# A change to a kernel

A Trainium2 kernel in raw Bass. Each change is traced through the code before it is run; then its result is given, and at the end why.

## The inputs

The reference program's inputs, by name, type and shape:

~~~text
x: float32 [1, 128, 512]
ctx_2048: float32 [1, 12544, 512]
L0_xattn_q_w: float32 [512, 512]
L0_xattn_q_b: float32 [512]
L0_xattn_k_w: float32 [512, 512]
L0_xattn_k_b: float32 [512]
L0_xattn_v_w: float32 [512, 512]
L0_xattn_v_b: float32 [512]
L0_xattn_k_img_w: float32 [512, 512]
L0_xattn_k_img_b: float32 [512]
L0_xattn_v_img_w: float32 [512, 512]
L0_xattn_v_img_b: float32 [512]
L0_xattn_o_w: float32 [512, 512]
L0_xattn_o_b: float32 [512]
L0_xattn_norm_q_w: float32 [512]
L0_xattn_norm_k_w: float32 [512]
L0_xattn_norm_k_img_w: float32 [512]
L0_attn_wq_codes: float32 [512, 2048]
L0_attn_wq_scales: float32 [16, 2048]
L0_attn_bq: float32 [2048]
L0_attn_wk_codes: float32 [512, 2048]
L0_attn_wk_scales: float32 [16, 2048]
L0_attn_bk: float32 [2048]
L0_attn_wv_codes: float32 [512, 2048]
L0_attn_wv_scales: float32 [16, 2048]
L0_attn_bv: float32 [2048]
L0_attn_wo_codes: float32 [2048, 512]
L0_attn_wo_scales: float32 [64, 512]
L0_attn_bo: float32 [512]
L0_ffn_gate_w: float32 [32, 512]
L0_ffn_gate_bias: float32 [32]
L0_ffn_w1: float32 [32, 512, 256]
L0_ffn_w2: float32 [32, 256, 512]
L0_ffn_w3: float32 [32, 512, 256]
L0_ffn_shared_gate: float32 [512, 512]
L0_ffn_shared_up: float32 [512, 512]
L0_ffn_shared_down: float32 [512, 512]
~~~

## The kernel

This version passes the check below. Parts that the changes do not touch are left out, as marked.

~~~python
import concourse.bass as bass
from concourse import mybir
from contextlib import ExitStack
F32 = mybir.dt.float32
F32R = mybir.dt.float32r
ALU = mybir.AluOpType
ACT = mybir.ActivationFunctionType
AX = mybir.AxisListType
P = 128
D = 512
DC = D // P
NH, HD = 16, 32
HC = P // HD
NK = 12544
IMG = 257
GK = 512
GT = GK // P
TXT0 = IMG - 1
NG = 1 + (NK - TXT0) // GK
assert TXT0 + (NG - 1) * GK == NK and IMG <= GK
SH, SD = 16, 128
SF = SH * SD
HB = 4
NB = SH // HB
QB = 32
NE, NF = 32, 256
NGRP, TOPG, TOPK = 4, 2, 4
GE = NE // NGRP
FS = 512
RSCALE = 2.0
BIG = 3.0e38
LN_EPS, RMS_EPS = 1e-5, 1e-6
class Event:
    def __init__(self, sem, per=0, by=1):
        self.sem, self.per, self.by, self.n = sem, per, by, 0
    def done(self, ins):
        ins.then_inc(self.sem, self.by)
        self.n += 1
        return self.n
    def part(self, ins):
        ins.then_inc(self.sem, 16)
    def wait(self, eng, rnd, n):
        eng.wait_ge(self.sem, (rnd * self.per + n) * self.by)
def program(nc, t, out):
    ctx = ExitStack()
    with ctx:
        base = (nc.sbuf_base + 31) // 32 * 32
        KB = 1024
        ctx.enter_context(nc.sbuf_tensor("arena", [P, 207 * KB // 4 + 128], F32))
        def sb(name, off, shape, dt=F32):
            return nc.alloc_sbuf_tensor_at(name, shape, dt, offset=base + off)
        def event(name, per=0, by=1):
            return Event(ctx.enter_context(nc.semaphore(name)), per, by)
        W_NAMES = ["k_img", "v_img", "k", "v"]
        RAW_AT, W_AT = (0, 8, 136, 176), (64, 80, 0, 16)
        w_hi = [sb(f"w_hi_{n}", W_AT[i] * KB, [P, DC, D], F32R) for i, n in enumerate(W_NAMES)]
        w_lo = [sb(f"w_lo_{n}", (W_AT[i] + 8) * KB, [P, DC, D], F32R) for i, n in enumerate(W_NAMES)]
# ... lines 58 to 60 left out
        NST = 3
# ... lines 62 to 69 left out
        NP = 4
# ... lines 71 to 96 left out
        qf, qn = [ot_sb, sb("q_text", 204 * KB, [P, D])], sb("q_normed", 200 * KB, [P, D])
        p_tail = sb("p_tail", 176 * KB, [P, NP, GK])[:, :, IMG:]
        QKV = "qvk"
        codes = {n: sb(f"codes_{n}", off * KB, [P, DC, SF]) for n, off in (("q", 0), ("v", 64), ("k", 32))}
        codes_o = sb("codes_o", 96 * KB, [P, SH, D])
        NRING = 3
# ... lines 103 to 109 left out
        sp, spt, sot = sq, sk, skt
        bo_row = sb("bo_row", 192 * KB, [P, D])
        x1 = sb("x1", 194 * KB, [P, D])
        yn, ynt = sb("yn", 198 * KB, [P, D]), sb("ynt", 200 * KB, [P, D])
        s_max, s_nb, s_sum, s_rec = (small[:, i:i + SH] for i in (0, 16, 32, 48))
        NR = 8
        SLOT_AT = (72, 84, 24, 36, 48, 60, 144, 156)
        w13 = [sb(f"w13_{i}", SLOT_AT[i] * KB, [P, DC, 2 * NF]) for i in range(NR)]
        w2 = [sb(f"w2_{i}", (SLOT_AT[i] + 8) * KB, [P, NF // P, D]) for i in range(NR)]
        sh_w = [sb(f"shared_{n}", 8 * i * KB, [P, DC, FS]) for i, n in enumerate(["gate", "up", "down"])]
        cmp_a = sb("cmp_a", 128 * KB, [P, NE, NE])
        cmp_b = sb("cmp_b", 132 * KB, [P, NE, NE])
        gate_w = sb("gate_w", 196 * KB, [P, DC, NE])
        gate_b = sb("gate_b", 196 * KB + 512, [P, NE])
        earlier = sb("earlier", 202 * KB, [P, NE, NE])
        rt = sb("router", 168 * KB, [P, 16, NE])
        sh_e, sh_a = sb("sh_e", 170 * KB, [P, FS]), sb("sh_a", 172 * KB, [P, FS])
        sh_h, sh_ht = sb("sh_h", 174 * KB, [P, FS]), sb("sh_ht", 176 * KB, [P, FS])
        m_e = [sb(f"m_e{i}", (178 + i) * KB, [P, NF]) for i in range(2)]
        m_h = [sb(f"m_h{i}", (180 + i) * KB, [P, NF]) for i in range(2)]
        m_ht = [sb(f"m_ht{i}", (182 + i) * KB, [P, NF]) for i in range(2)]
        g_col = sb("g_col", 184 * KB, [P, NR])
        x2 = sb("x2", 186 * KB, [P, D])
        x3, x3t = sb("x3", 188 * KB, [P, D]), sb("x3t", 190 * KB, [P, D])
        y_out = sb("y_out", 200 * KB, [P, D])
        score, sc, tmp, sel, gw, rank = (rt[:, i, :] for i in range(6))
        top8 = rt[:, 8, :].rearrange("p (g e) -> p g e", g=NGRP)
        gs, gmask, grank = (rt[:, 9 + i, 0:NGRP] for i in range(3))
        wsum, wrec = rt[:, 14, 0:1], rt[:, 15, 0:1]
        ps = [ctx.enter_context(nc.psum_tensor(f"ps{i}", [P, 512], F32)) for i in range(8)]
        ps_a, ps_t, ps_pt, ps_o = ps[0:2], ps[2], (ps[3], ps[7]), ps[4]
        ps_s = ps[5:7]
        NS = len(ps_s)
# ... lines 143 to 150 left out
        e_qh, e_qt, e_qst, e_qlo = event("q_scaled"), event("q_transposed"), event("q_stacked"), event("q_low_stacked")
# ... lines 152 to 159 left out
        HALVES = 2
# ... lines 161 to 173 left out
        e_ring = [event(f"ring_loaded{i}", by=16 * P // QB) for i in range(NRING)]
        e_bo, e_deq = event("bo_loaded", by=16), event("dequantised")
        e_deqp = event("dequantised_qv")
        e_ln, e_lnt, e_lntc = event("normed"), event("normed_t"), event("normed_t_stored")
# ... lines 178 to 181 left out
        e_so, e_soc = event("self_out"), event("self_out_stored")
        e_sf, e_x2 = event("self_final"), event("x_after_self")
        e_shw, e_gate = event("shared_loaded", by=16), event("gate_loaded", by=16)
        e_ew = [event(f"expert_loaded{i}", 1, 48) for i in range(NR)]
        e_lg, e_lge, e_gw = event("logits"), event("logits_exp"), event("gate_weights")
        e_tri = event("earlier_made")
        e_sg, e_sge, e_shh, e_sht, e_shtc = (event(n) for n in ("shared_h", "shared_exp", "shared_hidden",
                                                               "shared_t", "shared_t_stored"))
        e_h, e_he, e_hid, e_ht, e_htc, e_y = (event(n, NR) for n in ("expert_h", "expert_exp", "expert_hidden",
                                                                    "expert_t", "expert_t_stored", "expert_y"))
        e_gc = event("gate_columns", 1)
        e_m1, e_m2, e_m3 = (event(n, NR) for n in ("expert_exp_plus1", "expert_sigmoid", "expert_gate"))
        e_yd, e_fin = event("y_done"), event("finished")
        ps_pj, ps_tr, ps_sc = ps[0:2], ps[2:4], ps[4:8]
        ps_lg, ps_sg, ps_su, ps_y, ps_h, ps_ht = ps[0], ps[1], ps[3], ps[4], ps[5:7], (ps[7], ps[2])
        def rows_of(ap):
            return ap.partition_broadcast(P)
        cxt = t["ctx_t"].rearrange("(c p) k -> p c k", p=P)
        def wview(ap):
            return ap.rearrange("(c p) o -> p c o", p=P)
        def steps(eng, step, peeled=0):
            step(eng, 0, 0)
            step(eng, 1, 1)
            step(eng, 2, 0)
            rounds = (NG - 3) // 2 - peeled
            with eng.Fori(0, rounds) as i:
                step(eng, i * 2 + 3, 1, loop=True)
                step(eng, i * 2 + 4, 0, loop=True)
            for s in range(3 + 2 * rounds, NG + 2):
                step(eng, s, s % 2)
        def parts(s, loop):
            return (loop or s < NG), (loop or 1 <= s <= NG), (loop or s >= 2)
        def mask(s, loop):
            if not loop and s == 1:
                return 0, IMG
            if not loop and s == 2:
                return 1, GK
            return 0, GK
        N_POOL = 2 + 2 + 1 + 1 + 2 + 4
        block = ctx.enter_context(nc.Block())
        def scales(n, c):
            return (QKV + "o").index(n) * DC + c
        def ring_free(eng, item):
            old = item - NRING
            if old >= 2 * DC:
                e_deq.wait(eng, 0, old - 2 * DC + 1)
            elif old >= 0:
                e_deqp.wait(eng, 0, old + 1)
        def ring_loaded(eng, item):
            e_ring[item % NRING].wait(eng, 0, item // NRING + 1)
            return ring[item % NRING]
        def dequantise(eng, n, c, done):
            e_codes[n].wait(eng, 0, 1)
            scale = ring_loaded(eng, scales(n, c))[:, :]
            part = codes_o[:, c * HB:(c + 1) * HB, :] if n == "o" else codes[n][:, c, :]
            if n == "o":
                scale = scale.rearrange("p (c f) -> p c f", c=HB)
            done.done(eng.tensor_tensor(part, part, scale, ALU.mult))
        @block.sync
        def _(eng):
            e_x.done(eng.dma_start(x_sb[:, :], t["x"]))
            def load_weight(i):
                e_w[i].done(eng.dma_start(stage[i][:, :, :], wview(t[W_NAMES[i] + "_wt"])))
            load_weight(0)
            def load(g):
                if isinstance(g, int) and g == 0:
                    src = cxt[:, :, 0:GK]
                elif isinstance(g, int):
                    src = cxt[:, :, TXT0 + (g - 1) * GK:TXT0 + g * GK]
                else:
                    src = cxt[:, :, bass.ds(g * GK + (TXT0 - GK), GK)]
                e_cx.done(eng.dma_start(cx[:, :, :], src))
# ... lines 254 to 261 left out
            load_weight(3)
            def step(eng, s, par, loop=False):
                if not loop and s >= NG:
                    return
                if loop or s < NG - 1:
                    e_clo.wait(eng, s, GT)
                    load(s + 1)
                if not loop and s == 1:
                    e_qlo.wait(eng, 0, 2 * HC)
                    for i, n in enumerate(["o_b", "v_b", "v_img_b"]):
                        e_orows.done(eng.dma_start(o_rows[:, i, :], rows_of(t[n])))
                    e_vp.wait(eng, 0, GT)
                for half in range(HALVES):
                    e_klo.wait(eng, s, (half + 1) * GT // HALVES)
                    if half == 0 and (loop or s >= 2):
                        e_qk.wait(eng, s - 2, NH)
                    keys = slice(half * GK // HALVES, (half + 1) * GK // HALVES)
                    for r, part in enumerate((kt_hi, kt_lo, kt_hi)):
                        for j in range(HC):
                            e_stk.part(eng.dma_start(stk[par][r * HD:(r + 1) * HD, j::HC, keys].bitcast(F32),
                                                     part[j * HD:(j + 1) * HD, :, keys].bitcast(F32)))
                if not loop and s == 1:
                    e_qk.wait(eng, 0, NH)
                    e_wo.done(eng.dma_start(wo[:, :, :], wview(t["o_wt"])))
            steps(eng, step, peeled=1)
            blocks = range(P // QB)
            def load_codes(n):
                e_codes[n].done(eng.dma_start((codes_o if n == "o" else codes[n])[:, :, :],
                                              t[f"w{n}_codes"].rearrange("(c p) f -> p c f", p=P)))
# ... lines 291 to 301 left out
            def load_bias(n):
                e_bias[n].done(eng.dma_start(qkv[n][:, :], rows_of(t["b" + n])))
# ... lines 304 to 331 left out
            def load_expert(e, i):
                one = slice(e, e + 1) if isinstance(e, int) else bass.ds(e, 1)
                for half, n in enumerate(("w1", "w3")):
                    e_ew[i].part(eng.dma_start(w13[i][:, :, half * NF:(half + 1) * NF],
                                               t[n][one, :, :].rearrange("o (c p) f -> p (o c) f", p=P)))
                e_ew[i].part(eng.dma_start(w2[i][:, :, :], t["w2"][one, :, :].rearrange("o (c p) f -> p (o c) f", p=P)))
            for i in range(NR):
# ... lines 339 to 342 left out
                else:
                    e_deq.wait(eng, 0, DC + NB)
                load_expert(i, i)
            with eng.Fori(0, NE // NR - 1) as k:
# ... lines 347 to 353 left out
        def _(eng):
# ... lines 355 to 367 left out
            def rsqrt(dst, src, eps):
                eng.tensor_tensor(r_t, src, eps, ALU.add).then_inc(e_pool.sem, 1)
                n_pool[0] += 1
                e_pool.wait(eng, 0, n_pool[0])
                e_rs.done(eng.tensor_tensor(dst, r_t, minus_half, ALU.pow))
# ... lines 373 to 375 left out
            def key_norm(s, j):
                e_sq.wait(eng, s, j + 1)
                e_rt.done(eng.tensor_tensor(k_t[:, j:j + 1], k_ss[:, j:j + 1], rms_eps, ALU.add))
                e_rt.wait(eng, s, j + 1)
                e_r.done(eng.tensor_tensor(k_r[:, j:j + 1], k_t[:, j:j + 1], minus_half, ALU.pow))
            def step(eng, s, par, loop=False):
                proj, _, _ = parts(s, loop)
                if not proj:
                    return
                e_cx.wait(eng, s, 1)
                for j in range(GT):
                    part = slice(j * P, (j + 1) * P)
                    if loop or s > 0:
                        e_vp.wait(eng, s, j + 1 - GT)
                    e_chi.done(eng.tensor_tensor(cx_hi[:, :, part], cx[:, :, part],
                                                 one_col.unsqueeze(2).broadcast_to((P, DC, P)), ALU.mult))
                    e_chi.wait(eng, s, j + 1)
                    e_clo.done(eng.tensor_tensor(cx_lo[:, :, part], cx[:, :, part], cx_hi[:, :, part].bitcast(F32),
                                                 ALU.subtract))
                if not loop and s == 1:
                    e_wlo.wait(eng, 0, 4)
                    e_pz.done(eng.memset(p_tail, 0.0))
                for j in range(GT):
                    key_norm(s, j)
                if not loop and s == 0:
                    e_qsq.wait(eng, 0, 1)
                    rsqrt(q_r, q_ss, rms_eps)
            steps(eng, step)
            for c in range(DC):
                dequantise(eng, "q", c, e_deqp)
            dequantise(eng, "v", 0, e_deqp)
            e_var.wait(eng, 0, 2)
            rsqrt(rstd, mv[:, 1:2], ln_eps)
            for c in range(1, DC):
                dequantise(eng, "v", c, e_deqp)
            e_x1.wait(eng, 0, 1)
            eng.memset(earlier[:, :, :], 1.0).then_inc(e_pool.sem, 1)
            n_pool[0] += 1
            e_pool.wait(eng, 0, n_pool[0])
            e_tri.done(eng.affine_select(out=earlier[:, :, :], in_=earlier[:, :, :], compare_op=ALU.is_gt, fill=0.0,
                                         base=0, pattern=[[1, NE], [-1, NE]], channel_multiplier=0))
            e_var.wait(eng, 0, 3)
            rsqrt(rstd, mv[:, 1:2], ln_eps)
        @block.scalar
        def _(eng):
            copy, exp, square = ACT.Copy, ACT.Exp, ACT.Square
            def split_weight(i):
                e_w[i].wait(eng, 0, 1)
                e_whi.done(eng.activation(w_hi[i][:, :, :], stage[i][:, :, :], copy))
            e_lnxt.wait(eng, 0, 1)
            e_lnxc.done(eng.activation(ln_xt[:, :], ps_o[:, :], copy))
            split_weight(0)
            split_weight(1)
            e_pool.wait(eng, 0, N_POOL)
            def stack_queries(i):
                e_qt.wait(eng, 0, i + 1)
                for j in range(HC):
                    head = ps_pt[i][j * HD:(j + 1) * HD, :].rearrange("p (c q) -> p c q", c=DC)
                    for r in range(2):
                        e_qst.done(eng.activation(q_st[i][r * HD:(r + 1) * HD, j::HC, :], head, copy))
            def prepare(h):
                if h == 8:
                    e_qb.wait(eng, 0, 1)
                    e_qsq.done(eng.activation(q_sq[:, :], qf[0][:, :], square, scale=D ** -0.5, accum_out=q_ss))
                if h == 10:
                    e_wlo.wait(eng, 0, 2)
                    split_weight(2)
                if h in (11, 13):
                    stack_queries((h - 11) // 2)
                if h == 14:
                    e_qp.wait(eng, 0, 1)
                    split_weight(3)
            def step(eng, s, par, loop=False):
                proj, score, end = parts(s, loop)
                g = s - 1
                lo, hi = mask(s, loop)
                for h in range(NH):
                    j = h // 2 - 1
                    if proj and h % 2 == 0 and 0 <= j < GT:
                        e_kb.wait(eng, s, j + 1)
                        if loop or s > 0 or j >= 2:
                            e_kt.wait(eng, s, j + 1 - 2)
                        e_sq.done(eng.activation(kn[j % 2][:, :], kb[j % 2][:, :], square, scale=D ** -0.5,
                                                 accum_out=k_ss[:, j:j + 1]))
                    if score:
                        e_nm.wait(eng, g, h + 1)
                        if loop or g > 0 or h >= NP:
                            e_pt.wait(eng, g, h + 1 - NP)
                        if not loop and s == 1 and h == 0:
                            e_wlo.wait(eng, 0, 4)
                        pb = p_sb[h % NP]
                        if not loop and s == 2:
                            e_mask.done(eng.activation(pb[:, 0:1], zero_col, copy))
                        e_exp.done(eng.activation(pb[:, lo:hi], ps_s[h % NS][:, lo:hi], exp,
                                                  bias=nm[1 - par][:, h:h + 1], accum_out=ls[1 - par][:, h:h + 1]))
                    if end and h == 3:
                        e_pv.wait(eng, s - 2, NH)
                        if loop or s > 2:
                            e_ot.wait(eng, s - 2, 0)
                        e_oc.done(eng.activation(ot_sb[:, :], ps_o[:, :], copy))
                    if proj and h % 2 == 0 and 0 <= j < GT:
                        e_r.wait(eng, s, j + 1)
                        e_kn.done(eng.activation(kn[j % 2][:, :], kb[j % 2][:, :], copy, scale=k_r[:, j:j + 1]))
                    j = h // 2 - 2
                    if proj and h % 2 == 0 and 0 <= j < GT:
                        e_kt.wait(eng, s, j + 1)
                        e_khi.done(eng.activation(kt_hi[:, :, j * P:(j + 1) * P],
                                                  ps_t[:, :].rearrange("p (c k) -> p c k", c=DC), copy))
                    j = h // 2 - GT
                    if proj and h % 2 == 1 and j >= 0:
                        e_vp.wait(eng, s, j + 1)
                        if loop or s >= 2:
                            e_pv.wait(eng, s - 2, NH)
                        if not loop and s == 1 and j == 0:
                            e_wlo.wait(eng, 0, 3)
                        e_v.done(eng.activation(v_sb[par][:, j, :], ps_a[j % 2][:, :], copy))
                    if not loop and s == 0:
                        prepare(h)
                if score:
                    e_dm.wait(eng, g, 1)
                    if loop or g > 0:
                        e_osc.wait(eng, g, 0)
                    e_al.done(eng.activation(al, dm, exp))
            steps(eng, step)
            e_at.wait(eng, 0, 1)
            e_atc.done(eng.activation(xnt[:, :], ps_t[:, :], copy))
            e_lnt.wait(eng, 0, 1)
            e_lntc.done(eng.activation(ynt[:, :], ps_t[:, :], copy))
            for i, dst in enumerate((sqt, skt)):
                for b in range(NB):
                    e_tr.wait(eng, 0, NB * i + b + 1)
                    e_trc.done(eng.activation(dst[:, b * 512:(b + 1) * 512], ps_tr[b % 2][:, :], copy))
            for b in range(NB):
                e_smax.wait(eng, 0, b + 1)
# ... lines 510 to 512 left out
                                               bias=s_nb[:, h:h + 1], scale=SD ** -0.5, accum_out=s_sum[:, h:h + 1]))
            for b in range(NB):
                e_spt.wait(eng, 0, b + 1)
                e_sptc.done(eng.activation(spt[:, b * 512:(b + 1) * 512], ps_tr[b % 2][:, :], copy))
                if b:
                    e_so.wait(eng, 0, b)
                    e_soc.done(eng.activation(sot[:, (b - 1) * 512:b * 512], ps_sc[b - 1][:, :], copy))
            e_so.wait(eng, 0, NB)
            e_soc.done(eng.activation(sot[:, (NB - 1) * 512:], ps_sc[NB - 1][:, :], copy))
            e_lnt.wait(eng, 0, 2)
            e_lntc.done(eng.activation(x3t[:, :], ps_t[:, :], copy))
            e_lg.wait(eng, 0, 1)
            e_lge.done(eng.activation(score, ps_lg[:, 0:NE], exp, scale=-1.0))
            e_sg.wait(eng, 0, 2)
            e_sge.done(eng.activation(sh_e[:, :], ps_sg[:, :], exp, scale=-1.0))
            e_sht.wait(eng, 0, 1)
            e_shtc.done(eng.activation(sh_ht[:, :], ps_t[:, :], copy))
            with eng.Fori(0, NE // NR) as k:
                for i in range(NR):
                    e_h.wait(eng, k, i + 1)
                    e_he.done(eng.activation(m_e[i % 2][:, :], ps_h[i % 2][:, 0:NF], exp, scale=-1.0))
                    e_ht.wait(eng, k, i + 1)
                    e_htc.done(eng.activation(m_ht[i % 2][:, :], ps_ht[i % 2][:, 0:NF], copy))
        @block.vector
        def _(eng):
            def chain(ins):
                n = e_dve.done(ins)
                e_dve.wait(eng, 0, n)
                return n
            n_rsqrt = iter((1, 3, 4))
            def layernorm(dst, src, done=None):
                chain(eng.bn_stats(stats, src))
                e_var.done(eng.bn_aggr(mv, stats))
                e_rs.wait(eng, 0, next(n_rsqrt))
                last = eng.tensor_scalar(dst, src, mv[:, 0:1], rstd, ALU.subtract, ALU.mult)
                return chain(last) if done is None else done.done(last)
            def split_weight(i):
                e_whi.wait(eng, 0, i + 1)
                e_wlo.done(eng.tensor_tensor(w_lo[i][:, :, :], stage[i][:, :, :], w_hi[i][:, :, :].bitcast(F32),
                                             ALU.subtract))
            e_x.wait(eng, 0, 1)
            layernorm(ln_x[:, :], x_sb[:, :], e_lnx)
            split_weight(0)
            split_weight(1)
            e_kbias.wait(eng, 0, 2)
            e_pool.wait(eng, 0, N_POOL)
            def prepare(h):
                if h == 7:
                    e_qrows.wait(eng, 0, 4)
                    e_qp.wait(eng, 0, 1)
                    e_qb.done(eng.tensor_tensor(qf[0][:, :], ps_s[0][:, :], q_rows[:, 0, :], ALU.add))
                if h == 9:
                    e_rs.wait(eng, 0, 2)
                    chain(eng.scalar_tensor_tensor(qn[:, :], qf[0][:, :], q_r, q_rows[:, 1, :], ALU.mult, ALU.mult))
                    for i in range(2):
                        e_qh.done(eng.scalar_tensor_tensor(qf[i][:, :], qn[:, :], HD ** -0.5, q_rows[:, 2 + i, :],
                                                           ALU.mult, ALU.mult))
                if h in (11, 13):
                    i = (h - 11) // 2
                    e_qst.wait(eng, 0, 2 * HC * (i + 1))
                    for j in range(HC):
                        e_qlo.done(eng.tensor_tensor(q_st[i][2 * HD:3 * HD, j::HC, :],
                                                     ps_pt[i][j * HD:(j + 1) * HD, :].rearrange("p (c q) -> p c q", c=DC),
                                                     q_st[i][0:HD, j::HC, :].bitcast(F32), ALU.subtract))
                if h == 12:
                    split_weight(2)
                if h == 15:
                    split_weight(3)
            def step(eng, s, par, loop=False):
                proj, score, end = parts(s, loop)
                g = s - 1
                lo, hi = mask(s, loop)
                st = 0 if (not loop and s == 2) else 1
                for h in range(NH):
                    if score:
                        old = nm_init if (not loop and s in (1, 2)) else nm[par]
                        e_qk.wait(eng, g, h + 1)
                        e_gm.done(eng.tensor_reduce(ngm[:, h:h + 1], ps_s[h % NS][:, lo:hi], AX.X, ALU.max, negate=True))
                        e_gm.wait(eng, g, h + 1)
                        e_nm.done(eng.tensor_tensor(nm[1 - par][:, h:h + 1], ngm[:, h:h + 1], old[:, h:h + 1], ALU.min))
                    j = h // 2
                    if proj and h % 2 == 1 and j < GT:
                        e_kp.wait(eng, s, j + 1)
                        if loop or s > 0 or j >= 2:
                            e_kn.wait(eng, s, j + 1 - 2)
                        bias = k_bias[:, 0 if (not loop and s == 0) else 1, :]
                        e_kb.done(eng.tensor_tensor(kb[j % 2][:, :], ps_a[j % 2][:, :], bias, ALU.add))
                    gp, hp = (g, h - 2) if h >= 2 else (g - 1, h - 2 + NH)
                    if (score and h >= 2) or (end and h < 2):
                        e_pt.wait(eng, gp, hp + 1)
                        if loop or s >= 2 or h >= 4:
                            e_pv.wait(eng, gp, hp + 1 - 2)
                        e_pte.done(eng.tensor_copy(pt_sb[hp % 2][:, :], ps_pt[hp % 2][:, :]))
                    if end and h == 1:
                        e_al.wait(eng, s - 2, 1)
                        if loop or s > 2:
                            e_l2.wait(eng, s - 2, 0)
                            e_oadd.wait(eng, s - 2, 0)
                        e_l1.done(eng.tensor_tensor(l_st[st], l_st[st], al, ALU.mult))
                        e_exp.wait(eng, s - 2, NH)
                        e_l1.wait(eng, s - 2, 1)
                        e_l2.done(eng.tensor_tensor(l_st[st], l_st[st], ls[par], ALU.add))
                        o3 = o_st[st][:, :].rearrange("p (h d) -> p h d", h=NH)
                        e_osc.done(eng.tensor_tensor(o3, o3, al.unsqueeze(2).broadcast_to((P, NH, HD)), ALU.mult))
                    if end and h == 5:
                        e_ot.wait(eng, s - 2, 1)
                        e_osc.wait(eng, s - 2, 1)
                        e_oadd.done(eng.tensor_tensor(o_st[st][:, :], ps_t[:, :], o_st[st][:, :], ALU.add))
                    j = h // 2 - 2
                    if proj and h % 2 == 0 and 0 <= j < GT:
                        e_khi.wait(eng, s, j + 1)
                        part = slice(j * P, (j + 1) * P)
                        e_klo.done(eng.tensor_tensor(kt_lo[:, :, part], ps_t[:, :].rearrange("p (c k) -> p c k", c=DC),
                                                     kt_hi[:, :, part].bitcast(F32), ALU.subtract))
                    if not loop and s == 0:
                        prepare(h)
                if score:
                    e_nm.wait(eng, g, NH)
                    old = nm_init if (not loop and s in (1, 2)) else nm[par]
                    if loop or s >= 2:
                        e_al.wait(eng, g, 0)
                    e_dm.done(eng.tensor_tensor(dm, nm[1 - par], old, ALU.subtract))
# ... lines 635 to 644 left out
            e_ap.wait(eng, 0, 1)
            chain(eng.tensor_tensor(xn[:, :], ps_a[0][:, :], o_rows[:, 0, :], ALU.add))
            e_x1.done(eng.tensor_tensor(x1[:, :], xn[:, :], x_sb[:, :], ALU.add))
            e_x1.wait(eng, 0, 1)
            layernorm(yn[:, :], x1[:, :], e_ln)
            def add_bias(n, b):
                part = qkv[n][:, b * 512:(b + 1) * 512]
                e_bias[n].wait(eng, 0, 1)
                e_pj.wait(eng, 0, NB * QKV.index(n) + b + 1)
                e_pjb.done(eng.tensor_tensor(part, ps_pj[b % 2][:, :], part, ALU.add))
            for b in range(NB):
                add_bias("q", b)
            for b in range(NB):
                add_bias("v", b)
                if b:
                    dequantise(eng, "k", b - 1, e_deq)
            dequantise(eng, "k", DC - 1, e_deq)
            for b in range(NB):
                add_bias("k", b)
            for c in range(NB // 2):
                dequantise(eng, "o", c, e_deq)
            for b in range(NB):
                bank = ps_sc[b][:, :].rearrange("p (h k) -> p h k", h=HB)
                hs = slice(b * HB, (b + 1) * HB)
                e_ss.wait(eng, 0, b + 1)
                chain(eng.tensor_reduce(s_max[:, hs], bank, AX.X, ALU.max))
                e_smax.done(eng.tensor_scalar(s_nb[:, hs], s_max[:, hs], -SD ** -0.5, None, ALU.mult))
            for c in range(NB // 2, NB):
                dequantise(eng, "o", c, e_deq)
            for b in range(NB):
                hs = slice(b * HB, (b + 1) * HB)
                e_sexp.wait(eng, 0, (b + 1) * HB)
                chain(eng.reciprocal(s_rec[:, hs], s_sum[:, hs]))
                part = sp[:, b * 512:(b + 1) * 512].rearrange("p (h k) -> p h k", h=HB)
                e_sn.done(eng.tensor_tensor(part, part, s_rec[:, hs].unsqueeze(2).broadcast_to((P, HB, P)), ALU.mult))
            e_bo.wait(eng, 0, 1)
            chain(eng.tensor_tensor(x1[:, :], x1[:, :], bo_row[:, :], ALU.add))
            e_sf.wait(eng, 0, 1)
            e_x2.done(eng.tensor_tensor(x2[:, :], ps_pj[0][:, :], x1[:, :], ALU.add))
            e_x2.wait(eng, 0, 1)
            layernorm(x3[:, :], x2[:, :], e_ln)
            e_gate.wait(eng, 0, 2)
            e_tri.wait(eng, 0, 1)
            e_lge.wait(eng, 0, 1)
            chain(eng.tensor_scalar(score, score, 1.0, None, ALU.add))
            chain(eng.reciprocal(score, score))
            chain(eng.tensor_tensor(sc, score, gate_b[:, :], ALU.add))
            for i in range(NGRP):
                chain(eng.max(top8[:, i, :], sc[:, i * GE:(i + 1) * GE]))
            chain(eng.tensor_tensor(gs, top8[:, :, 0], top8[:, :, 1], ALU.add))
            def ranks(dst, v, n):
                other = v.unsqueeze(1).broadcast_to((P, n, n))
                own = v.unsqueeze(2).broadcast_to((P, n, n))
                a, b = cmp_a[:, 0:n, 0:n], cmp_b[:, 0:n, 0:n]
                chain(eng.tensor_tensor(a, other, own, ALU.is_gt))
                chain(eng.tensor_tensor(b, other, own, ALU.is_equal))
                chain(eng.tensor_tensor(b, b, earlier[:, 0:n, 0:n], ALU.mult))
                chain(eng.tensor_tensor(a, a, b, ALU.add))
                chain(eng.tensor_reduce(dst, a, AX.X, ALU.add))
            ranks(grank, gs, NGRP)
            chain(eng.tensor_scalar(gmask, grank, float(TOPG), None, ALU.is_lt))
            chain(eng.tensor_tensor(tmp.rearrange("p (g e) -> p g e", g=NGRP), sc.rearrange("p (g e) -> p g e", g=NGRP),
                                    gmask.unsqueeze(2).broadcast_to((P, NGRP, GE)), ALU.mult))
            ranks(rank, tmp, NE)
            chain(eng.tensor_scalar(sel, rank, float(TOPK), None, ALU.is_lt))
            chain(eng.tensor_tensor(gw, score, sel, ALU.mult))
            chain(eng.tensor_reduce(wsum, gw, AX.X, ALU.add))
            chain(eng.tensor_scalar(wsum, wsum, 1e-20, None, ALU.add))
            chain(eng.reciprocal(wrec, wsum))
            e_gw.done(eng.tensor_scalar(gw, gw, wrec, RSCALE, ALU.mult, ALU.mult))
            e_gw.wait(eng, 0, 1)
            e_sge.wait(eng, 0, 1)
            chain(eng.tensor_scalar(sh_e[:, :], sh_e[:, :], 1.0, None, ALU.add))
            chain(eng.reciprocal(sh_e[:, :], sh_e[:, :]))
            chain(eng.tensor_tensor(sh_a[:, :], ps_sg[:, :], sh_e[:, :], ALU.mult))
            e_shh.done(eng.tensor_tensor(sh_h[:, :], ps_su[:, :], sh_a[:, :], ALU.mult))
            with eng.Fori(0, NE // NR) as k:
                e_gc.done(eng.tensor_copy(g_col[:, :], gw[:, bass.ds(k * NR, NR)]))
                e_gc.wait(eng, k, 1)
                for i in range(NR):
                    m = m_e[i % 2][:, :]
                    e_he.wait(eng, k, i + 1)
                    e_m1.done(eng.tensor_scalar(m, m, 1.0, None, ALU.add))
                    e_m1.wait(eng, k, i + 1)
                    e_m2.done(eng.reciprocal(m, m))
                    e_m2.wait(eng, k, i + 1)
                    e_m3.done(eng.scalar_tensor_tensor(m, ps_h[i % 2][:, 0:NF], g_col[:, i:i + 1], m, ALU.mult, ALU.mult))
                    e_m3.wait(eng, k, i + 1)
                    e_hid.done(eng.tensor_tensor(m_h[i % 2][:, :], ps_h[i % 2][:, NF:2 * NF], m, ALU.mult))
            e_yd.wait(eng, 0, 1)
            e_fin.done(eng.tensor_tensor(y_out[:, :], ps_y[:, :], x2[:, :], ALU.add))
        @block.tensor
        def _(eng):
            def transposes(dst, src):
                for c in range(4):
                    last = eng.transpose(dst[:, c * P:(c + 1) * P], src[:, c * P:(c + 1) * P], ident[:, :])
                return last
            def split_product(dst, a, b, lo, hi):
                steps = [(x, y) for (a_hi, a_lo), (b_hi, b_lo) in zip(a, b) for x, y in ((a_hi, b_hi), (a_hi, b_lo), (a_lo, b_hi))]
                for k in range(lo, hi):
                    last = eng.matmul(dst, *steps[k], start=(k == 0), stop=(k == len(steps) - 1))
                return last
            e_pool.wait(eng, 0, 2)
            e_lnx.wait(eng, 0, 1)
            e_lnxt.done(transposes(ps_o, ln_x))
            def project_queries():
                e_lnxc.wait(eng, 0, 1)
                e_wq.wait(eng, 0, 1)
                for c in range(DC):
                    last = eng.matmul(ps_s[0][:, :], ln_xt[:, c * P:(c + 1) * P], wq[:, c, :], start=(c == 0), stop=(c == DC - 1))
                e_qp.done(last)
            def transpose_queries():
                for i in range(2):
                    e_qh.wait(eng, 0, i + 1)
                    e_qt.done(transposes(ps_pt[i], qf[i]))
            def step(eng, s, par, loop=False):
# ... lines 761 to 766 left out
                for h in range(NH):
                    if score:
# ... lines 769 to 772 left out
                        e_qk.done(eng.matmul(ps_s[h % NS][:, :], q_st[qi][0:NST * HD, h, :], stk[1 - par][0:NST * HD, h, :],
                                             start=True, stop=True))
                    if not loop and s <= 1 and h in (0, 8):
                        e_wlo.wait(eng, 0, 2 * s + 1 + h // 8)
                    if not loop and s == 1 and h == 2:
                        e_pz.wait(eng, 0, 1)
                    if proj:
                        u, half = divmod(h, 2)
                        i, j = divmod(u, GT)
                        if half == 0:
                            if i == 0:
                                e_clo.wait(eng, s, j + 1)
                            if u >= 2 + GT:
                                e_v.wait(eng, s, u - 1 - GT)
                            elif u >= 2:
                                e_kb.wait(eng, s, u - 1)
                            elif loop or s > 0:
                                e_v.wait(eng, s, u - 1)
                        part = slice(j * P, (j + 1) * P)
                        halves = [(cx_hi[:, k, part], cx_lo[:, k, part]) for k in range(DC)]
                        w = [(w_hi[wi + i][:, k, :], w_lo[wi + i][:, k, :]) for k in range(DC)]
                        n = 3 * DC // 2
                        last = split_product(ps_a[u % 2][:, :], halves, w, half * n, (half + 1) * n)
                        if half:
                            (e_kp, e_vp)[i].done(last)
                    gp, hp = (g, h - 2) if h >= 2 else (g - 1, h - 2 + NH)
                    if (score and h >= 2) or (end and h < 2):
                        e_exp.wait(eng, gp, hp + 1)
                        if loop or s >= 2 or h > 3:
                            e_pte.wait(eng, gp, hp - 1)
                        e_pt.done(transposes(ps_pt[hp % 2], p_sb[hp % NP]))
                    j = h // 2 - 2
                    if proj and h % 2 == 0 and 0 <= j < GT:
# ... lines 806 to 808 left out
                        if loop or s > 0 or j > 0:
                            e_klo.wait(eng, s, j)
                        e_kt.done(transposes(ps_t, kn[j % 2]))
                    gp, hp = (g, h - 3) if h >= 3 else (g - 1, h - 3 + NH)
                    if (score and h >= 3) or (end and h < 3):
                        e_pte.wait(eng, gp, hp + 1)
# ... lines 815 to 845 left out
            def project(n):
                i = QKV.index(n)
                (e_deq if n == "k" else e_deqp).wait(eng, 0, DC if n == "k" else DC * (i + 1))
                for b in range(NB):
                    if NB * i + b >= 2:
# ... lines 851 to 855 left out
            def transpose_heads(n, first):
                for b in range(NB):
                    e_pjb.wait(eng, 0, NB * QKV.index(n) + b + 1)
                    if first + b >= 2:
                        e_trc.wait(eng, 0, first + b - 1)
                    e_tr.done(transposes(ps_tr[b % 2], qkv[n][:, b * 512:(b + 1) * 512]))
# ... lines 862 to 872 left out
            for b in range(NB + 1):
# ... lines 874 to 878 left out
                if b:
                    e_sptc.wait(eng, 0, b)
                    for h in range((b - 1) * HB, b * HB):
                        part = slice(h * P, (h + 1) * P)
                        last = eng.matmul(ps_sc[b - 1][:, (h % HB) * P:(h % HB + 1) * P], sv[:, part], spt[:, part], start=True, stop=True)
                    e_so.done(last)
            e_soc.wait(eng, 0, NB)
            e_deq.wait(eng, 0, DC + NB)
            for h in range(SH):
                last = eng.matmul(ps_pj[0][:, :], sot[:, h * P:(h + 1) * P], codes_o[:, h, :], start=(h == 0), stop=(h == SH - 1))
            e_sf.done(last)
            e_ln.wait(eng, 0, 2)
            e_lnt.done(transposes(ps_t, x3))
            e_lntc.wait(eng, 0, 2)
            e_gate.wait(eng, 0, 2)
            def times_x3(dst, w):
                for c in range(DC):
                    last = eng.matmul(dst, x3t[:, c * P:(c + 1) * P], w[:, c, :], start=(c == 0), stop=(c == DC - 1))
                return last
            e_lg.done(times_x3(ps_lg[:, 0:NE], gate_w))
            e_shw.wait(eng, 0, 3)
            e_sg.done(times_x3(ps_sg[:, :], sh_w[0]))
            e_sg.done(times_x3(ps_su[:, :], sh_w[1]))
            def shared_down(c):
                return eng.matmul(ps_y[:, :], sh_ht[:, c * P:(c + 1) * P], sh_w[2][:, c, :], start=(c == 0), stop=(c == DC - 1),
                                  skip_group_check=True)
            def expert_up(k, i):
                e_ew[i % NR].wait(eng, k + i // NR, 1)
                if not isinstance(k, int) or k * NR + i > 1:
                    e_hid.wait(eng, k, i - 1)
                e_h.done(times_x3(ps_h[i % 2][:, :], w13[i % NR]))
            def expert_transpose(k, i):
                e_hid.wait(eng, k, i + 1)
                for c in range(NF // P):
                    last = eng.transpose(ps_ht[i % 2][:, c * P:(c + 1) * P], m_h[i % 2][:, c * P:(c + 1) * P], ident[:, :])
                e_ht.done(last)
            def expert_down(k, i):
                e_htc.wait(eng, k, i + 1)
                for c in range(NF // P):
                    last = eng.matmul(ps_y[:, :], m_ht[i % 2][:, c * P:(c + 1) * P], w2[i % NR][:, c, :], start=False, stop=False,
                                      skip_group_check=True)
                e_y.done(last)
            def experts(k, first=False, final=False):
                for i in range(NR):
                    if not (final and i == NR - 1) and not (first and i == 0):
                        expert_up(k, i + 1)
                    if not (first and i == 0):
                        expert_down(k, i - 1)
                    expert_transpose(k, i)
            expert_up(0, 0)
            expert_up(0, 1)
            e_shh.wait(eng, 0, 1)
            e_sht.done(transposes(ps_t, sh_h))
            e_shtc.wait(eng, 0, 1)
            shared_down(0)
            experts(0, first=True)
            with eng.Fori(1, NE // NR - 1) as k:
                experts(k)
            experts(NE // NR - 1, final=True)
            expert_down(NE // NR - 1, NR - 1)
            for c in range(1, DC):
                last = shared_down(c)
            e_yd.done(last)
NAMES = ["q_b", "k_b", "v_b", "k_img_b", "v_img_b", "o_b", "norm_q_w", "norm_k_w", "norm_k_img_w"]
def kernel(**inputs):
    import numpy as np
    import concourse.bacc as bacc
    from concourse import mybir as mb
    from concourse.bass_utils import run_bass_kernel_spmd as run
    def lay(a):
        return np.ascontiguousarray(np.asarray(a))
# ... lines 950 to 962 left out
    t = {n: nc.dram_tensor(n, a.shape, mb.dt.from_np(a.dtype), kind="ExternalInput").ap() for n, a in arrays.items()}
    out = nc.dram_tensor("out", (P, D), mb.dt.float32, kind="ExternalOutput").ap()
# ... lines 965 to 968 left out
~~~

## The check

Each version is built for the chip and then run in the instruction-level simulator with its race detector on. The run must end, and the outputs must be finite and agree with the reference within bounds. A version can fail by a data race, a semaphore race, a deadlock, NaN or inf, wrong values, a read of memory that it has not written, or a refusal by the build. The simulator fills memory that was never written with NaN and refuses most reads of bytes that still belong to an earlier tile. The race detector takes semaphore waits and drains, with what follows from them, as order. Queue order serves between TensorE's matmuls and transposes, except in the row-tile case below; on another engine it does not order a compute instruction's write after an earlier compute instruction's read, whatever the distance. It also counts as data races, when nothing orders them, two engines on one PSUM bank and 32-partition quadrant, reads included; two matmuls from different row tiles of one tiling mode into one bank and quadrant; and two Pool instructions in which different Q7 cores both read or both write the same 16 partitions, the cores being counted from each operand's start partition. A wait on an engine's compute instruction covers its earlier compute instructions. Most reads of SBUF or PSUM bytes last written under another tensor's name are refused, padding included.

## Change 1, to the kernel above

~~~diff
--- before.py
+++ after.py
@@ -116,6 +116,9 @@
         SLOT_AT = (72, 84, 24, 36, 48, 60, 144, 156)
         w13 = [sb(f"w13_{i}", SLOT_AT[i] * KB, [P, DC, 2 * NF]) for i in range(NR)]
         w2 = [sb(f"w2_{i}", (SLOT_AT[i] + 8) * KB, [P, NF // P, D]) for i in range(NR)]
+        w13_hi = [sb(f"w13_hi{i}", (96 + 8 * i) * KB, [P, DC, 2 * NF], F32R) for i in range(2)]
+        w13_lo = [sb(f"w13_lo{i}", (112 + 8 * i) * KB, [P, DC, 2 * NF], F32R) for i in range(2)]
+        x3t_hi, x3t_lo = (sb(f"x3t_{n}", at * KB, [P, D], F32R) for n, at in (("hi", 192), ("lo", 194)))
         sh_w = [sb(f"shared_{n}", 8 * i * KB, [P, DC, FS]) for i, n in enumerate(["gate", "up", "down"])]
         cmp_a = sb("cmp_a", 128 * KB, [P, NE, NE])
         cmp_b = sb("cmp_b", 132 * KB, [P, NE, NE])
@@ -190,6 +193,8 @@
         e_h, e_he, e_hid, e_ht, e_htc, e_y = (event(n, NR) for n in ("expert_h", "expert_exp", "expert_hidden",
                                                                     "expert_t", "expert_t_stored", "expert_y"))
         e_gc = event("gate_columns", 1)
+        e_x3hi, e_x3lo = event("x3_hi"), event("x3_lo")
+        e_ehi, e_elo, e_elast = (event(n, NR) for n in ("expert_hi", "expert_lo", "expert_lo_last"))
         e_m1, e_m2, e_m3 = (event(n, NR) for n in ("expert_exp_plus1", "expert_sigmoid", "expert_gate"))
         e_yd, e_fin = event("y_done"), event("finished")
         ps_pj, ps_tr, ps_sc = ps[0:2], ps[2:4], ps[4:8]
@@ -219,6 +224,15 @@
             return 0, GK
         N_POOL = 2 + 2 + 1 + 1 + 2 + 4
         block = ctx.enter_context(nc.Block())
+        LC = DC - 1
+        def split_low(eng, k, i, chunks, done):
+            e_ehi.wait(eng, k, i + 1)
+            done.done(eng.tensor_tensor(w13_lo[i % 2][:, chunks, :], w13[i % NR][:, chunks, :],
+                                        w13_hi[i % 2][:, chunks, :].bitcast(F32), ALU.subtract))
+        def rounds_of_experts(eng, one_round):
+            with eng.Fori(0, NE // NR - 1) as k:
+                one_round(k, NR)
+            one_round(NE // NR - 1, NR - 2)
         def scales(n, c):
             return (QKV + "o").index(n) * DC + c
         def ring_free(eng, item):
@@ -416,6 +430,12 @@
                                          base=0, pattern=[[1, NE], [-1, NE]], channel_multiplier=0))
             e_var.wait(eng, 0, 3)
             rsqrt(rstd, mv[:, 1:2], ln_eps)
+            for i in range(2):
+                split_low(eng, 0, i, slice(0, LC), e_elo)
+            def one_round(k, n):
+                for i in range(n):
+                    split_low(eng, k, i + 2, slice(0, LC), e_elo)
+            rounds_of_experts(eng, one_round)
         @block.scalar
         def _(eng):
             copy, exp, square = ACT.Copy, ACT.Exp, ACT.Square
@@ -437,12 +457,12 @@
                 if h == 8:
                     e_qb.wait(eng, 0, 1)
                     e_qsq.done(eng.activation(q_sq[:, :], qf[0][:, :], square, scale=D ** -0.5, accum_out=q_ss))
-                if h == 10:
+                if h == 6:
                     e_wlo.wait(eng, 0, 2)
                     split_weight(2)
-                if h in (11, 13):
-                    stack_queries((h - 11) // 2)
-                if h == 14:
+                if h in (10, 11):
+                    stack_queries(h - 10)
+                if h == 9:
                     e_qp.wait(eng, 0, 1)
                     split_weight(3)
             def step(eng, s, par, loop=False):
@@ -519,20 +539,30 @@
                     e_soc.done(eng.activation(sot[:, (b - 1) * 512:b * 512], ps_sc[b - 1][:, :], copy))
             e_so.wait(eng, 0, NB)
             e_soc.done(eng.activation(sot[:, (NB - 1) * 512:], ps_sc[NB - 1][:, :], copy))
+            def split_high(k, i):
+                e_ew[i % NR].wait(eng, k + i // NR, 1)
+                e_ehi.done(eng.activation(w13_hi[i % 2][:, :, :], w13[i % NR][:, :, :], copy))
+            e_sf.wait(eng, 0, 1)
+            split_high(0, 0)
             e_lnt.wait(eng, 0, 2)
             e_lntc.done(eng.activation(x3t[:, :], ps_t[:, :], copy))
+            e_x3hi.done(eng.activation(x3t_hi[:, :], ps_t[:, :], copy))
             e_lg.wait(eng, 0, 1)
             e_lge.done(eng.activation(score, ps_lg[:, 0:NE], exp, scale=-1.0))
+            split_high(0, 1)
             e_sg.wait(eng, 0, 2)
             e_sge.done(eng.activation(sh_e[:, :], ps_sg[:, :], exp, scale=-1.0))
             e_sht.wait(eng, 0, 1)
             e_shtc.done(eng.activation(sh_ht[:, :], ps_t[:, :], copy))
-            with eng.Fori(0, NE // NR) as k:
+            def one_round(k, n):
                 for i in range(NR):
                     e_h.wait(eng, k, i + 1)
                     e_he.done(eng.activation(m_e[i % 2][:, :], ps_h[i % 2][:, 0:NF], exp, scale=-1.0))
+                    if i < n:
+                        split_high(k, i + 2)
                     e_ht.wait(eng, k, i + 1)
                     e_htc.done(eng.activation(m_ht[i % 2][:, :], ps_ht[i % 2][:, 0:NF], copy))
+            rounds_of_experts(eng, one_round)
         @block.vector
         def _(eng):
             def chain(ins):
@@ -567,17 +597,17 @@
                     for i in range(2):
                         e_qh.done(eng.scalar_tensor_tensor(qf[i][:, :], qn[:, :], HD ** -0.5, q_rows[:, 2 + i, :],
                                                            ALU.mult, ALU.mult))
-                if h in (11, 13):
-                    i = (h - 11) // 2
+                if h in (11, 12):
+                    i = h - 11
                     e_qst.wait(eng, 0, 2 * HC * (i + 1))
                     for j in range(HC):
                         e_qlo.done(eng.tensor_tensor(q_st[i][2 * HD:3 * HD, j::HC, :],
                                                      ps_pt[i][j * HD:(j + 1) * HD, :].rearrange("p (c q) -> p c q", c=DC),
                                                      q_st[i][0:HD, j::HC, :].bitcast(F32), ALU.subtract))
-                if h == 12:
-                    split_weight(2)
-                if h == 15:
-                    split_weight(3)
+                if h == 10:
+                    e_qh.wait(eng, 0, 2)
+                if h in (8, 10):
+                    split_weight(h // 2 - 2)
             def step(eng, s, par, loop=False):
                 proj, score, end = parts(s, loop)
                 g = s - 1
@@ -656,9 +686,7 @@
                 add_bias("q", b)
             for b in range(NB):
                 add_bias("v", b)
-                if b:
-                    dequantise(eng, "k", b - 1, e_deq)
-            dequantise(eng, "k", DC - 1, e_deq)
+                dequantise(eng, "k", b, e_deq)
             for b in range(NB):
                 add_bias("k", b)
             for c in range(NB // 2):
@@ -669,20 +697,23 @@
                 e_ss.wait(eng, 0, b + 1)
                 chain(eng.tensor_reduce(s_max[:, hs], bank, AX.X, ALU.max))
                 e_smax.done(eng.tensor_scalar(s_nb[:, hs], s_max[:, hs], -SD ** -0.5, None, ALU.mult))
-            for c in range(NB // 2, NB):
-                dequantise(eng, "o", c, e_deq)
             for b in range(NB):
                 hs = slice(b * HB, (b + 1) * HB)
                 e_sexp.wait(eng, 0, (b + 1) * HB)
                 chain(eng.reciprocal(s_rec[:, hs], s_sum[:, hs]))
                 part = sp[:, b * 512:(b + 1) * 512].rearrange("p (h k) -> p h k", h=HB)
                 e_sn.done(eng.tensor_tensor(part, part, s_rec[:, hs].unsqueeze(2).broadcast_to((P, HB, P)), ALU.mult))
+            for c in range(NB // 2, NB):
+                dequantise(eng, "o", c, e_deq)
             e_bo.wait(eng, 0, 1)
             chain(eng.tensor_tensor(x1[:, :], x1[:, :], bo_row[:, :], ALU.add))
             e_sf.wait(eng, 0, 1)
             e_x2.done(eng.tensor_tensor(x2[:, :], ps_pj[0][:, :], x1[:, :], ALU.add))
             e_x2.wait(eng, 0, 1)
             layernorm(x3[:, :], x2[:, :], e_ln)
+            split_low(eng, 0, 0, slice(LC, DC), e_elast)
+            e_x3hi.wait(eng, 0, 1)
+            e_x3lo.done(eng.tensor_tensor(x3t_lo[:, :], ps_t[:, :], x3t_hi[:, :].bitcast(F32), ALU.subtract))
             e_gate.wait(eng, 0, 2)
             e_tri.wait(eng, 0, 1)
             e_lge.wait(eng, 0, 1)
@@ -705,6 +736,7 @@
             chain(eng.tensor_scalar(gmask, grank, float(TOPG), None, ALU.is_lt))
             chain(eng.tensor_tensor(tmp.rearrange("p (g e) -> p g e", g=NGRP), sc.rearrange("p (g e) -> p g e", g=NGRP),
                                     gmask.unsqueeze(2).broadcast_to((P, NGRP, GE)), ALU.mult))
+            split_low(eng, 0, 1, slice(LC, DC), e_elast)
             ranks(rank, tmp, NE)
             chain(eng.tensor_scalar(sel, rank, float(TOPK), None, ALU.is_lt))
             chain(eng.tensor_tensor(gw, score, sel, ALU.mult))
@@ -718,8 +750,8 @@
             chain(eng.reciprocal(sh_e[:, :], sh_e[:, :]))
             chain(eng.tensor_tensor(sh_a[:, :], ps_sg[:, :], sh_e[:, :], ALU.mult))
             e_shh.done(eng.tensor_tensor(sh_h[:, :], ps_su[:, :], sh_a[:, :], ALU.mult))
-            with eng.Fori(0, NE // NR) as k:
-                e_gc.done(eng.tensor_copy(g_col[:, :], gw[:, bass.ds(k * NR, NR)]))
+            def one_round(k, n):
+                e_gc.done(eng.tensor_copy(g_col[:, :], gw[:, k * NR:(k + 1) * NR] if isinstance(k, int) else gw[:, bass.ds(k * NR, NR)]))
                 e_gc.wait(eng, k, 1)
                 for i in range(NR):
                     m = m_e[i % 2][:, :]
@@ -731,6 +763,9 @@
                     e_m3.done(eng.scalar_tensor_tensor(m, ps_h[i % 2][:, 0:NF], g_col[:, i:i + 1], m, ALU.mult, ALU.mult))
                     e_m3.wait(eng, k, i + 1)
                     e_hid.done(eng.tensor_tensor(m_h[i % 2][:, :], ps_h[i % 2][:, NF:2 * NF], m, ALU.mult))
+                    if i < n:
+                        split_low(eng, k, i + 2, slice(LC, DC), e_elast)
+            rounds_of_experts(eng, one_round)
             e_yd.wait(eng, 0, 1)
             e_fin.done(eng.tensor_tensor(y_out[:, :], ps_y[:, :], x2[:, :], ALU.add))
         @block.tensor
@@ -792,7 +827,10 @@
                         halves = [(cx_hi[:, k, part], cx_lo[:, k, part]) for k in range(DC)]
                         w = [(w_hi[wi + i][:, k, :], w_lo[wi + i][:, k, :]) for k in range(DC)]
                         n = 3 * DC // 2
-                        last = split_product(ps_a[u % 2][:, :], halves, w, half * n, (half + 1) * n)
+                        if not loop and s == 0 and j * P >= IMG:
+                            last = eng.matmul(ps_a[u % 2][:, :], halves[0][0], w[0][0], start=True, stop=True) if half else None
+                        else:
+                            last = split_product(ps_a[u % 2][:, :], halves, w, half * n, (half + 1) * n)
                         if half:
                             (e_kp, e_vp)[i].done(last)
                     gp, hp = (g, h - 2) if h >= 2 else (g - 1, h - 2 + NH)
@@ -903,10 +941,19 @@
                 return eng.matmul(ps_y[:, :], sh_ht[:, c * P:(c + 1) * P], sh_w[2][:, c, :], start=(c == 0), stop=(c == DC - 1),
                                   skip_group_check=True)
             def expert_up(k, i):
-                e_ew[i % NR].wait(eng, k + i // NR, 1)
                 if not isinstance(k, int) or k * NR + i > 1:
                     e_hid.wait(eng, k, i - 1)
-                e_h.done(times_x3(ps_h[i % 2][:, :], w13[i % NR]))
+                e_ehi.wait(eng, k, i + 1)
+                w_hi, w_lo = w13_hi[i % 2], w13_lo[i % 2]
+                for c in range(DC):
+                    for x in (x3t_hi, x3t_lo):
+                        eng.matmul(ps_h[i % 2][:, :], x[:, c * P:(c + 1) * P], w_hi[:, c, :], start=(c == 0 and x is x3t_hi),
+                                   stop=False)
+                e_elo.wait(eng, k, i + 1)
+                e_elast.wait(eng, k, i + 1)
+                for c in range(DC):
+                    last = eng.matmul(ps_h[i % 2][:, :], x3t_hi[:, c * P:(c + 1) * P], w_lo[:, c, :], start=False, stop=(c == DC - 1))
+                e_h.done(last)
             def expert_transpose(k, i):
                 e_hid.wait(eng, k, i + 1)
                 for c in range(NF // P):
@@ -925,6 +972,7 @@
                     if not (first and i == 0):
                         expert_down(k, i - 1)
                     expert_transpose(k, i)
+            e_x3lo.wait(eng, 0, 1)
             expert_up(0, 0)
             expert_up(0, 1)
             e_shh.wait(eng, 0, 1)
~~~

### Trace

1. The diff, in order.
- New buffers: `w13_hi` at 96 and 104 KB, `w13_lo` at 112 and 120 KB (8 KB each), `x3t_hi` at 192 KB and `x3t_lo` at 194 KB (2 KB each).
- New events: `e_x3hi`, `e_x3lo`, and `e_ehi`, `e_elo`, `e_elast` with per = 8.
- New helpers: `split_low` and `rounds_of_experts` (k = 0..2 in a loop with n = 8, then k = 3 with n = 6).
- Pool: after its last rsqrt it makes chunks 0..2 of every `w13_lo`.
- Scalar: `prepare` is reordered (split 2 at h 6, split 3 at h 9, stacks at 10 and 11). `split_high` and a second read of `ps_t` are added.
- Vector: `prepare` is reordered (splits at 8 and 10, low stacks at 11 and 12). The k dequantise comes one trip earlier and o chunks 2 and 3 later. `x3t_lo` and chunk 3 of `w13_lo` are added.
- Tensor: one short matmul replaces the product for group 0 with j*128 >= 257. `expert_up` becomes 12 products and loses its `e_ew` wait. `e_x3lo.wait` is added.

2. Space and aliases. The new weight buffers span 96..128 KB. `codes_o` is 16*512*4 = 32 KB, the same range. Slot 1 ends at 84+12 = 96 and `cmp_a` starts at 128. Is `codes_o` still being read when `w13_hi[0]` is written? Its last reader is the product ending in `e_sf.done(last)`, and scalar does `e_sf.wait(eng, 0, 1)` before `split_high(0, 0)`. Pool and vector write `w13_lo` only after `e_ehi`, which follows that. Closed.

3. `x3t_hi` covers `bo_row`, read by vector under `chain`, then `e_ln` 2, then `e_lnt` 2, then scalar writes. `x3t_lo` covers `x1` (194..196). Its last reader is the `x2` add, followed by `e_x2.wait(eng, 0, 1)` on vector itself. `gate_w` starts at 196. Closed.

4. Counts. `split_high` runs for experts 0 and 1, then 3*8 + 6 more = 32. Vector and Pool each do the same 32. `split_low(eng, k, i + 2, ...)` waits `e_ehi` at 8k+i+3, the count for expert 8k+i+2. `expert_up(0, 8)` waits 9. For k = 1, i = 3, `expert_up(1, 4)` waits 13, expert 12. The last, `expert_up(3, 7)`, waits 32. Each semaphore has one incrementing engine, so no wait can be met by another's increment.

5. Reuse of the two halves. Can scalar overwrite `w13_hi[0]` with expert 2 while expert 0 is read? It first waits `e_h` 1, set by the last matmul of expert 0. That matmul comes after `e_elo` 1 and `e_elast` 1, so the Pool and vector reads are finished too. `w13_lo[0]` for expert 2 is written after `e_ehi` 3, which is after `e_h` 1. Pool writes chunks 0..2 and vector chunk 3, disjoint. A middle trip, k = 1, i = 5: expert 15 goes into half 1 after `e_h` 14, expert 13. Closed.

6. The removed `e_ew` wait also guarded `w2`. `split_high` waits `(k + i // NR + 1)*48`, all three DMAs, before `e_ehi`, and tensor waits `e_ehi` before the same expert's `expert_down`. For i = 9 the slot is 1 and the round k+1, correct. The reload waits are left out. `e_y` of an expert now follows every reader of its slot, and so does `e_h`.

7. Deadlock in the expert phase? Vector after x3 waits `e_ehi` 1, which needs `e_sf` and slot 0 only. `e_x3hi` needs `e_ln` 2, already given. Pool's 4th rsqrt precedes its splits, so `e_rs` 4 is not held. `split_low(eng, 0, 1, ...)` needs `e_ehi` 2, after `e_lge`, which needs only the gate product. Tensor then gets `e_elast` 2 mid-router and `e_shh` afterwards. Round 0: `e_h` 1, `e_he` 1, `e_hid` 1, `split_high` 2, `e_elast` 3, `expert_up(0, 2)`, then `expert_transpose(0, 1)` on `e_hid` 2, whose `e_he` 2 needs `e_h` 2, given before the round. At i = 6 scalar wants slot 0 of the next round. If its reload follows `e_y` 8k+1, that was issued at tensor trip 1. No cycle appears in the printed lines.

8. PSUM. Scalar reads `ps_t` twice, and vector reads it after `e_x3hi.wait`. Tensor's next write of that bank follows `e_x3lo.wait` and `e_shh`. Banks 5 and 6 are free after `e_soc` NB, and later by `e_hid`. In `expert_up` only c = 0 with `x3t_hi` has start, and nothing else enters the bank before the end. The Trainium skill's PSUM page says a matmul without the first flag adds where the bits are set, so all 12 products sum. hi*hi + lo*hi + hi*lo keeps near-fp32 precision.

9. Operand legality. Both matmul operands are F32R, with 128 and 512 columns into one bank. Pool's split touches SBUF only. The `ps_t` subtraction is on vector with one PSUM input. Inputs start at partition 0. `x is x3t_hi` compares handles. The local `w_hi`, `w_lo` stay inside `expert_up`.

10. The short matmul: only j = 3 (384 >= 257) qualifies, while j = 2 holds key 256 and stays full. With half 0, `last` is None but unused. With half 1 a started, stopped matmul fills the bank with finite values. Keys 384..511 are outside `mask` (0, 257) in group 0, and `p_tail` is zeroed before use, so finite rows of v meet zeros. Closed.

11. `prepare`. `w_hi[2]` overwrites stage 0 after `e_wlo` 2. Vector's split 2 at h 8 needs `e_whi` 3, from scalar h 6. Split 3 at h 10 needs `e_whi` 4, from scalar h 9, which needs `e_vp` 1 and `e_qp`. Klo 4 at vector h 10 needs khi 4 from scalar h 10, before its stack. Low stacks at 11 and 12 wait 8 and 16 of `e_qst`. `e_qh.wait(eng, 0, 2)` replaces the order that `e_qst` used to give before split 3. The scalar stack at h 10 waits `e_qt` 1; the call of `transpose_queries` is left out. Tensor passes h 12 on `e_v` 1 (scalar h 9), but h 14 needs `e_v` 2 (scalar h 11), so a call at h 14 or later would block. The places of `q_sq`, `wq` and `q_rows` are also unprinted; this stays a residual doubt.

12. Dequantise. k chunk 0 needs ring item 8, free after `e_deqp` 6, which Pool gives without vector past `e_var` 2. Item 11 needs `e_deq` 1, k chunk 0. Item 15 needs `e_deq` 5, o chunk 0, still before the softmax loop. Counts 8 for `DC + NB` are unchanged, and the later o chunks wait only on scores that do not need them. `load_scales` is left out.

13. Forecast: no fault is met in the printed lines. The riskiest new access is the write of `w13_hi` and `w13_lo` over `codes_o` and then over the half in use. `e_sf.wait(eng, 0, 1)` closes the first, and `e_h.wait(eng, k, i + 1)` before `split_high` closes the second. The residual risk is the unprinted placement around `prepare`. The version should pass.

Verdict before the run: it passes the check (chance of passing: 86 in 100).

### Result

The version passed the check.

## Why change 1 passed

A near version failed with a data race:

~~~text
RaceCondition: Single-core race (core 0)
WRITE(w_lo_v_56) without proper synchronization with prior op READ(q_rows_62) which is DVE instruction #16, but this WRITE is only synchronized with DVE instructions through #15.
Prior Instruction I-1726 : DVE TensorScalarPtr wait:S[dve_chain]>=2 out=[dt.float32@ot_sb_85_set:[[512, 128], [1, 512]]] in=[dt.float32@q_normed_95_set:[[512, 128], [1, 512]], 0.1767766952966369, dt.float32@q_rows_62_set+1024:[[2048, 128], [1, 512]]] op0=AluOpType.mult reverse0=False op1=AluOpType.mult reverse1=False apply_transpose=False is_tensor_scalar_addr=False is_scalar_tensor_tensor=True is_tensor_tensor_scan=False negate_second_output=False  update:S[q_scaled]++1
[cut]
~~~

From that version to this one (the hunks that bear on the fault; 15 others are left out):

~~~diff
--- before.py
+++ after.py
@@ -575,4 +605,6 @@
                                                      ps_pt[i][j * HD:(j + 1) * HD, :].rearrange("p (c q) -> p c q", c=DC),
                                                      q_st[i][0:HD, j::HC, :].bitcast(F32), ALU.subtract))
+                if h == 10:
+                    e_qh.wait(eng, 0, 2)
                 if h in (8, 10):
                     split_weight(h // 2 - 2)
~~~

The tightest place is vector's `prepare`. The change moves `split_weight(3)` from h 15 to h 10, ahead of the low stacks at h 11 and 12. That split writes `w_lo[3]`, 24 to 32 KB of the arena. The message shows that these bytes overlap `q_rows`, whose address is not printed. Rows 2 and 3 of `q_rows` are read at h 9 by the two `e_qh.done(...)` instructions.

In the passing kernel the order came indirectly: tensor waits `e_qh`, then `e_qt`, then scalar's `e_qst`. Vector waited `e_qst` at h 11 and 13, before the split at h 15.

The near version has the early split without `if h == 10: e_qh.wait(eng, 0, 2)`. Its message names `WRITE(w_lo_v_56)` against DVE #16, which reads `q_rows` at +1024 elements (row 2) and updates `q_scaled`. The order reached only #15, likely the chained `qn` product. The added wait for 2 covers both reads and cannot block, since both increments are issued at h 9 on the same engine.

The rule is the check's: queue order on VectorE does not order a write after an earlier read. The other hunks separating the versions do not touch this pair. A run with the expert changes but without the wait: not run.

On a chip. No chip run of this version is shown, and a pass in the simulator leaves that open.

The trace in hindsight. The forecast was right. Step 11 decided it: it says the wait "replaces the order that `e_qst` used to give before split 3", but leaves the place of `q_rows` as a doubt. The near message settles that overlap. Step 13 ranks the `codes_o` reuse as riskiest and does not mention `q_rows`.

Step 6 is false in "and so does `e_h`": a slot also holds `w2`, which `expert_down` reads after `e_h`, so only `e_y` follows every reader.

Steps 6 and 7 rested on the left-out reload waits, step 11 on the unprinted call of `transpose_queries` and the placements, step 12 on `load_scales`. The pass settles these doubts for the simulator only. The recounted 32 splits, 12 products and ring waits `e_deqp` 6, `e_deq` 1 and 5 hold.

To carry over. When a write on VectorE is moved earlier over bytes that its own earlier instructions read, check which wait used to carry the order indirectly and whether the move now puts the write ahead of it. If so, a wait that covers the readers (here one on their own event) or an explicit drain must stand before the write.
